# A change to a kernel

A Trainium2 kernel in raw Bass. Each change is traced through the code before it is run; then its result is given, and at the end why.

## The inputs

From the reference program:

~~~python
kernel_name = 'mk_adj_preln_d4_adj_r2_58a23c'
~~~

The reference program's inputs, by name, type and shape:

~~~text
x: float32 [8, 2048, 64]
adj: int32 [2048, 2048]
L0_gnn_W: float32 [64, 64]
L0_gnn_a: float32 [128, 1]
L0_gnn_gamma: float32 [2048]
L0_gnn_beta: float32 [2048]
L1_gnn_Wh: float32 [4, 64, 64]
L1_gnn_bh: float32 [4, 64]
L1_gnn_Wo: float32 [64, 256]
L1_gnn_bo: float32 [64]
L1_gnn_gamma: float32 [64]
L1_gnn_beta: float32 [64]
L2_gnn_weight: float32 [64, 64]
L2_gnn_query: float32 [64, 64]
L2_gnn_key_p: float32 [64, 64]
L3_gnn_W: float32 [64, 64]
L3_gnn_a: float32 [128, 1]
~~~

## The kernel

This version passes the check below. Parts that the changes do not touch are left out, as marked.

~~~python
import concourse.bass as bass
from concourse import mybir
from contextlib import ExitStack
F32 = mybir.dt.float32
F16 = mybir.dt.float16
I32 = mybir.dt.int32
ALU = mybir.AluOpType
ACT = mybir.ActivationFunctionType
AX = mybir.AxisListType
P = 128
B, N, D = 8, 2048, 64
NT = N // P
E = B * D
HEADS = 4
EPS = 1e-5
NEG = -9e15
DK = float(N) ** 0.5
NL = 16
RW = D + 2
NI = 2 + 2 * NL + 1
BY_RANK = [13, 8, 7, 7, 6, 6, 5, 5, 5, 5, 4, 4, 4, 3, 3, 2]
PLACE_OF = [8, 4, 5, 6, 7, 9, 10, 11, 12, 13, 14, 15, 3, 2, 1, 0]
SLOTS = [BY_RANK[PLACE_OF.index(t)] for t in range(NT)]
NU = 5
UNITS = [dict(heads=1, w=RW, slope=0.2, factor=1.0 / DK, add=True),
         dict(heads=HEADS, w=D, slope=None, factor=1.0, add=False),
         dict(heads=1, w=D, slope=None, factor=1.0, add=False),
         dict(heads=1, w=D, slope=0.01, factor=1.0, add=False),
         dict(heads=1, w=RW, slope=0.2, factor=1.0, add=True)]
NRB = 4
ROWBUF = [max(SLOTS[i::NRB]) * RW * B for i in range(NRB)]
AHEAD = 2
CHUNK = 6
NWB = 3
NSC = 3
NHR = 4
NPS = 4
JOB_AT = [0, NT, NT * (HEADS + 1), NT * (HEADS + 2), NT * (HEADS + 3)]
def job(u, t, h=0):
    return JOB_AT[u] + UNITS[u]["heads"] * t + h
def chunks(t):
    K = SLOTS[t]
    n = -(-K // CHUNK)
    return [(K * c // n, K * (c + 1) // n - K * c // n) for c in range(n)]
def act_part(u, n):
    return max(1, n // 4) if UNITS[u]["add"] else n // 3 if u in (1, 2) else n // 2
CHUNK_OF = {}
ACT_SIGNALS = {}
CHUNKS_BY, ACT_BY = [], []
def count_chunks():
    act = 0
    for u, un in enumerate(UNITS):
        for t in range(NT):
            if un["add"]:
                act += 1
            else:
                for h in range(un["heads"]):
                    for c, (_, n) in enumerate(chunks(t)):
                        CHUNK_OF[u, t, h, c] = len(CHUNK_OF)
                        act += act_part(u, n) > 0
                        ACT_SIGNALS[u, t, h, c] = act
            CHUNKS_BY.append(len(CHUNK_OF))
            ACT_BY.append(act)
count_chunks()
def last_chunk(u, t, h=0):
    return CHUNK_OF[u, t, h, len(chunks(t)) - 1]
TURN_OF = {(0, t): t for t in range(NT)}
for m in range(-1, NT + 10):
    for what, t in (("own", m + 1), ("next", m - 6)):
        if 0 <= t < NT:
            TURN_OF[what, t] = len(TURN_OF)
def gathered_by(g):
    return 16 * sum(SLOTS[i % NT] - 1 for i in range(g % NRB, g + 1, NRB))
def heads_job(j):
    return divmod(j, HEADS) if 0 <= j < NT * HEADS else None
H2 = -1
FAR_UNITS = ([dict(layer=0, keys=0, values=0, own=0, w=RW, slope=0.2, factor=1.0 / DK, add=True)]
             + [dict(layer=1, keys=h, values=h, own=h, w=D, slope=None, factor=1.0, add=False)
                for h in range(HEADS)]
             + [dict(layer=1, keys=H2, values=H2, own=None, w=D, slope=None, factor=1.0, add=False)]
             + [dict(layer=2, keys=0, values=1, own=2, w=D, slope=0.01, factor=1.0, add=False)]
             + [dict(layer=3, keys=0, values=0, own=0, w=RW, slope=0.2, factor=1.0, add=True)])
PROJ = [(1, RW), (HEADS, D), (3, D), (1, RW)]
BRANCHES = [[0], [1, 2, 3, 4, 5], [6], [7]]
NST, NOT = 4, 3
LAG = {0: 3, HEADS + 1: 4, HEADS + 2: 1}
PREP = 5
def stored_by(layer, slot):
    return 16 * len(range(slot, 4 * NT * (layer + 1), NST))
def far_steps(u):
    return NT + (LAG[u] + PREP - 1 if u in LAG else 5)
NV = 32
INFO_PARTS = [(0, 8), (8, 14), (14, NT)]
ROWS_ENDED = {5: [0], 6: [1], 7: [2], 8: [3], 9: [4, 5], 10: [6], 11: [7], 12: [8], 13: [9, 10], 14: [11],
              15: [12, 13, 14, 15]}
def program(nc, x, adj, L0_W, L0_a, L0_gamma, L0_beta, L1_Wh, L1_bh, L1_Wo, L1_bo, L1_gamma, L1_beta,
            L2_weight, L2_query, L2_key, L3_W, L3_a, out):
    xs = nc.dram_tensor("xs", (N, E), F32, kind="Internal").ap()
    info = nc.dram_tensor("info", (N, NI), F32, kind="Internal").ap()
    tabs = [nc.dram_tensor(f"tab{l}", (PROJ[l][0] * N, B * PROJ[l][1]), F32, kind="Internal").ap() for l in range(4)]
    h1_rows = nc.dram_tensor("h1_rows", (N, E), F32, kind="Internal").ap()
    h2_table = nc.dram_tensor("h2_table", (N, E), F32, kind="Internal").ap()
    h3_rows = nc.dram_tensor("h3_rows", (N, E), F32, kind="Internal").ap()
    finished = nc.dram_tensor("finished", (N, E), F32, kind="Internal").ap()
    tables = [tabs[0], h1_rows, h2_table, h3_rows, tabs[3]]
    ctx = ExitStack()
    with ctx:
        def sb(name, shape, dt=F32):
            return ctx.enter_context(nc.sbuf_tensor(name, shape, dt))
        def sem(name):
            return ctx.enter_context(nc.semaphore(name))
        big_w = 48512
        big = sb("big", [P, big_w])
        def taker(start):
            at = [start]
            def take(width):
                at[0] += width
                assert at[0] <= big_w, at[0]
                return big[:, at[0] - width:at[0]]
            return take
        X = big[:, 0:NT * E].rearrange("p (t e) -> p t e", t=NT)
        take = taker(NT * E)
        rowbuf = [take(w) for w in ROWBUF]
        wide_at = NT * E + sum(ROWBUF)
        wide = take(NWB * CHUNK * E)
        wbuf = wide.rearrange("p (i k e) -> p i k e", i=NWB, k=CHUNK)
        H0 = wide[:, 0:NT * E].rearrange("p (t e) -> p t e", t=NT)
        prod = take(CHUNK * E)
        work_at = wide_at + (NWB + 1) * CHUNK * E
        work = take(10 * E).rearrange("p (s e) -> p s e", s=10)
        sqn = take(2 * E).rearrange("p (s e) -> p s e", s=2)
        hring = take(NHR * E).rearrange("p (s e) -> p s e", s=NHR)
        nstage = take(NPS * 4 * RW).rearrange("p (s e) -> p s e", s=NPS)
        sc = take(NSC * BY_RANK[0] * B * HEADS).rearrange("p (s e) -> p s e", s=NSC)
        sc2 = take(BY_RANK[0] * B)
        hTo, aT, zA, zB = (work[:, 2 * i:2 * i + 2, :] for i in range(4))
        hT3 = zA
        no, na = work[:, 0:4, :], work[:, 4:6, :]
        take = taker(NT * E)
        mask = take(NT * N // 2).bitcast(F16).rearrange("p (t n) -> p t n", t=NT)
        wload = take(16 * D)
        XR = H0
        take = taker(wide_at + NT * E)
        ranked = take(N // 2).bitcast(F16)
        take = taker(wide_at + NT * E)
        later = take(4 * E // 2).bitcast(F16).rearrange("p (q s) -> p q s", q=4)
        triangle = take(2 * E).rearrange("p (i s) -> p i s", i=2)
        before, ones16 = (take(P // 2).bitcast(F16) for _ in range(2))
        onehot = take(E // 2).bitcast(F16)
        counts = take(E // 2).bitcast(F16)
        spread = take(N // 2).bitcast(F16).rearrange("p (t j) -> p t j", t=NT)
        classes, classi = take(NV), take(NV).bitcast(I32)
        take = taker(work_at)
        adjt = take(3 * N).bitcast(I32).rearrange("p (s n) -> p s n", s=3)
        places = take(N // 2).bitcast(F16)
        lists = take(NT * NL).rearrange("p (t k) -> p t k", t=NT)
        XI = take(NT * NI).rearrange("p (t e) -> p t e", t=NT)
        ones = take(P)
        cand = take(64).rearrange("p (i c) -> p i c", i=2)
        take = taker(work_at + 10 * E + 6 * E + NPS * 4 * RW)
        turned_w = take(3 * P).rearrange("p (i c) -> p i c", i=3)
        wqk = take(2 * P).rearrange("p (i c) -> p i c", i=2)
        abc = take(4 * D).rearrange("p (l o) -> p l o", l=2)
        valid = take(NT * NL).rearrange("p (t k) -> p t k", t=NT)
        junk = take(P)
        wtmp = take(D)
        xT, sqT, rT = work[:, 0:2, :], work[:, 2:4, :], work[:, 4:8, :]
        take = taker(NT * E)
        far_H = take(NT * E).rearrange("p (t e) -> p t e", t=NT)
        far_out = take(NT * E).rearrange("p (t e) -> p t e", t=NT)
        far_rows = [take(NT * RW) for _ in range(3)]
        far_kT, far_qT, far_e, far_pT, far_bias = (take(N) for _ in range(5))
        far_adj = take(N).bitcast(I32)
        stage = take(NST * E).rearrange("p (s e) -> p s e", s=NST)
        ot = take(NOT * E).rearrange("p (s e) -> p s e", s=NOT)
        aux = take(2 * E).rearrange("p (s e) -> p s e", s=2)
        hT = take(2 * E).rearrange("p (s e) -> p s e", s=2)
        sq = take(E)
        far_q, other = take(P), take(P)
        far_pairs = [take(2 * NT).rearrange("p (t c) -> p t c", c=2) for i in range(2)]
        ident = sb("ident", [P, P])
        WB = [sb("WB0", [P, 1, 2, RW]), sb("WB1", [P, HEADS, 2, D]), sb("WB2", [P, 3, 2, D]),
              sb("WB3", [P, 1, 2, RW])]
        WoB = sb("WoB", [P, HEADS, 2, D])
        MB = sb("MB", [P, HEADS + 1, 2, D])
        bh = sb("bh", [P, 2 * HEADS])
        rows64 = sb("rows64", [P, 3, D])
        centring = sb("centring", [P, P])
        averaging = sb("averaging", [P, P])
        SI = sb("SI", [P, NT, NI])
        mx = sb("mx", [P, 2, B * HEADS])
        stats = sb("stats", [P, 4, NT * B])
        sd = sb("sd", [P, NT * B])
        bn = sb("bn", [P, 2, 16])
        ln = sb("ln", [P, 4, 2 * B])
        epsc = sb("epsc", [P, 1])
        far_sum = sb("far_sum", [P, 3])
        small = sb("small", [P, 16, NT])
        flag = sb("flag", [P, 1], I32)
        placei = sb("placei", [P, NT], I32)
        iot = sb("iot", [P, NT], I32)
        gbias = SI[:, :, 2 + NL:2 + 2 * NL]
        gidx = SI[:, :, 2:2 + NL].bitcast(I32)
        gamma = SI[:, :, 0:1]
        beta = SI[:, :, 1:2]
        node = SI[:, :, 2 + 2 * NL:].bitcast(I32)
        PS = ctx.enter_context(nc.psum_tensor("PS", [P, 8 * 512], F32))
        def bank(i, n=1):
            return PS[:, i * 512:(i + n) * 512]
        tps = [bank(0), bank(1)]
        pps = [bank(2), bank(3), bank(4), bank(5)]
        wps = [bank(6), bank(7)]
        proj = pps[0:2] + wps
        C_BANK = [0, 1, 6]
        adj_loaded = [sem(f"adj_loaded{i}") for i in range(3)]
        adj_used = sem("adj_used")
        x_in = sem("x_in")
        w_in = sem("w_in")
        iota_made = sem("iota_made")
        ident_made = sem("ident_made")
        consts_made = sem("consts_made")
        triangle_made = sem("triangle_made")
        triangle_cast = sem("triangle_cast")
        onehot_made = sem("onehot_made")
        tiles_counted = sem("tiles_counted")
        counts_made = sem("counts_made")
        rank_summed = sem("rank_summed")
        place_made = sem("place_made")
        spread_made = sem("spread_made")
        places_summed = sem("places_summed")
        places_made = sem("places_made")
        places_cast = sem("places_cast")
        lists_made = sem("lists_made")
        info_scattered = sem("info_scattered")
        xc_made = sem("xc_made")
        xc_squared = sem("xc_squared")
        xvar_made = sem("xvar_made")
        xvar_logged = sem("xvar_logged")
        xvar_rooted = sem("xvar_rooted")
        h0_made = sem("h0_made")
        h0_turned = sem("h0_turned")
        bad_made = sem("bad_made")
        bad_summed = sem("bad_summed")
        flag_made = sem("flag_made")
        ordered = sem("ordered")
        w_turned = sem("w_turned")
        wqk_made = sem("wqk_made")
        w_multiplied = sem("w_multiplied")
        w_copied = sem("w_copied")
        w_terms = sem("w_terms")
        w_built = sem("w_built")
        order_done = sem("order_done")
        after_order = sem("after_order")
        scattered = sem("scattered")
        info_loaded = sem("info_loaded")
        x_part_loaded = [sem(f"x_part_loaded{i}") for i in range(4)]
        var_logged = sem("var_logged")
        bn_logged = sem("bn_logged")
        bn_affine = sem("bn_affine")
        z_logged = sem("z_logged")
        turned = sem("turned")
        turn_freed = sem("turn_freed")
        hrow_stored = [sem(f"hrow_stored{i}") for i in range(NHR)]
        half_stored = [sem(f"half_stored{i}") for i in range(NPS)]
        half_projected = sem("half_projected")
        half_staged = sem("half_staged")
        gathered = [sem(f"gathered{i}") for i in range(NRB)]
        self_loaded = [sem(f"self_loaded{i}") for i in range(NRB)]
        own_turned = sem("own_turned")
        ownT_made = sem("ownT_made")
        q_made = sem("q_made")
        q_used = sem("q_used")
        scored = sem("scored")
        exped = sem("exped")
        normed = sem("normed")
        dve_weighed = sem("dve_weighed")
        pool_weighed = sem("pool_weighed")
        act_weighed = sem("act_weighed")
        chunk_summed = sem("chunk_summed")
        summed = sem("summed")
        aggT_made = sem("aggT_made")
        z_made = sem("z_made")
        z_out = sem("z_out")
        z_added = sem("z_added")
        wo_summed = sem("wo_summed")
        h2_out = sem("h2_out")
        x_added = sem("x_added")
        beta_added = sem("beta_added")
        sum_used = sem("sum_used")
        o_scaled = sem("o_scaled")
        o_affine = sem("o_affine")
        o_relu = sem("o_relu")
        x1_added = sem("x1_added")
        mean_made = sem("mean_made")
        centred = sem("centred")
        squared = sem("squared")
        var_made = sem("var_made")
        sd_made = sem("sd_made")
        h_made = sem("h_made")
        h_turned = sem("h_turned")
        hT_made = sem("hT_made")
        attended = sem("attended")
        bn_made = sem("bn_made")
        bn_rooted = sem("bn_rooted")
        elu_in = sem("elu_in")
        elu_exped = sem("elu_exped")
        z_mean = sem("z_mean")
        z_centred = sem("z_centred")
        z_squared = sem("z_squared")
        z_var = sem("z_var")
        z_rooted = sem("z_rooted")
        x_final = sem("x_final")
        put_in_order = sem("put_in_order")
        out_stored = sem("out_stored")
        x_loaded = sem("x_loaded")
        z_leaky = sem("z_leaky")
        projected = sem("projected")
        staged = sem("staged")
        stage_stored = [sem(f"stage_stored{i}") for i in range(NST)]
        h2_stored = sem("h2_stored")
        z_turned = sem("z_turned")
        zT_made = sem("zT_made")
        wo_made = sem("wo_made")
        wo_out = sem("wo_out")
        h2_summed = sem("h2_summed")
        z_inverse = sem("z_inverse")
        z_affine = sem("z_affine")
        x1_made = sem("x1_made")
        f_sum_used = sem("f_sum_used")
        far_loaded = sem("far_loaded")
        far_adj_loaded = sem("far_adj_loaded")
        far_source = sem("far_source")
        far_turned = sem("far_turned")
        far_kT_made = sem("far_kT_made")
        far_q_made = sem("far_q_made")
        far_bias_made = sem("far_bias_made")
        far_scored = sem("far_scored")
        far_masked = sem("far_masked")
        far_p_turned = sem("far_p_turned")
        far_pT_made = sem("far_pT_made")
        far_summed = sem("far_summed")
        dve_done_far = [scored, normed, dve_weighed, q_used, sum_used, x_added, x1_added, o_scaled]
        block = ctx.enter_context(nc.Block())
        ADJ = adj.rearrange("(t p) n -> p t n", p=P)
        def bd(ap):
            return ap.rearrange("p (b d) -> p b d", d=D)
        def over_d(ap, n):
            return ap.unsqueeze(2).to_broadcast([P, n, D])
        def feature(r):
            return rows64[:, r, :].unsqueeze(1).to_broadcast([P, B, D])
        def width(u):
            return UNITS[u]["w"] * B
        def rows_of(u, t):
            return rowbuf[t % NRB][:, 0:SLOTS[t] * width(u)].rearrange("p (k e) -> p k e", e=width(u))
        def scores(u, t):
            nh, K = UNITS[u]["heads"], SLOTS[t]
            return sc[:, t % NSC, 0:nh * K * B].rearrange("p (h k b) -> p h k b", h=nh, k=K)
        def q_half(hp, h):
            lo = 4 + 2 * hp
            return bank(lo, 2).rearrange("p (q g c) -> p q g c", q=4, g=2)[:, :, h % 2, :]
        def norm_rows(l, t):
            return hring[:, (t + (0, 0, 2 * NT, 3 * NT)[l]) % NHR, :]
        def rows_free(engine, g):
            if g >= NRB:
                u, t = divmod(g - NRB, NT)
                if UNITS[u]["add"]:
                    engine.wait_ge(summed, NT * (u // 4) + t + 1)
                else:
                    engine.wait_ge(pool_weighed, CHUNKS_BY[g - NRB])
                    engine.wait_ge(act_weighed, ACT_BY[g - NRB])
        def rows_written(engine, u):
            if u in (0, 4):
                for i in range(NPS):
                    engine.wait_ge(half_stored[i], 16 * (2 * NT // NPS) * (1 if u == 0 else 2))
            else:
                for i in range(NHR):
                    engine.wait_ge(hrow_stored[i], 16 * (NT // NHR) * u)
        def ring_free(engine, k):
            if k >= 3 * NT + NHR:
                engine.wait_ge(turned, TURN_OF["next", k - NHR - 3 * NT] + 1)
            elif k >= NHR:
                engine.wait_ge(hrow_stored[k % NHR], 16 * (k // NHR))
        def table_far(u, tab):
            if tab == H2:
                return h2_table
            return tabs[FAR_UNITS[u]["layer"]][tab * N:(tab + 1) * N, :]
        def store_h2_far(sp, t):
            sp.wait_ge(h2_summed, NT * (HEADS - 2) + t + 1)
            sp.dma_start(h2_table[t * P:(t + 1) * P, :], far_H[:, t, :]).then_inc(h2_stored, 16)
# ... lines 390 to 404 left out
        def _(sp):
# ... lines 406 to 412 left out
            def store_halves(l, t):
                if 0 <= t < NT:
                    for q in range(2):
                        m = 2 * (NT * (l // 3) + t) + q
                        sp.wait_ge(half_staged, m + 1)
                        sp.dma_start(tabs[l][t * P:(t + 1) * P, q * 4 * RW:(q + 1) * 4 * RW], nstage[:, m % NPS, :])\
                          .then_inc(half_stored[m % NPS], 16)
            sp.wait_ge(scattered, 16 * NT)
            for i in range(4):
# ... lines 422 to 428 left out
                def load_self(u, t):
                    if 0 <= t < NT:
                        rows_free(sp, NT * u + t)
                        sp.dma_start(rowbuf[t % NRB][:, 0:width(u)], tables[u][t * P:(t + 1) * P, :])\
                          .then_inc(self_loaded[t % NRB], 16)
                def store_h(l, t):
                    if 0 <= t < NT:
                        k = NT * (0, 0, 2)[l] + t
                        sp.wait_ge(h_made, NT * (l - 1) + t + 1)
                        sp.dma_start(tables[2 * l - 1][t * P:(t + 1) * P, :], hring[:, k % NHR, :])\
                          .then_inc(hrow_stored[k % NHR], 16)
                def store_h2(t):
                    if 0 <= t < NT:
                        sp.wait_ge(h2_out, t + 1)
                        sp.dma_start(h2_table[t * P:(t + 1) * P, :], hring[:, (NT + t) % NHR, :])\
                          .then_inc(hrow_stored[(NT + t) % NHR], 16)
# ... lines 445 to 467 left out
            def far_away():
                def store(layer, t):
                    ng, w = PROJ[layer]
                    for q in range(4):
                        m = 4 * (NT * layer + t) + q
                        to = tabs[layer][0:ng * N, :].rearrange("(g t p) e -> t p g e", g=ng, p=P)
                        sp.wait_ge(staged, m + 1)
                        sp.dma_start(to[t, :, :, 2 * q * w:2 * (q + 1) * w],
                                     stage[:, m % NST, 0:2 * ng * w].rearrange("p (g c) -> p g c", g=ng))\
                          .then_inc(stage_stored[m % NST], 16)
                sp.wait_ge(ordered, 1)
                for i in range(NPS):
                    sp.wait_ge(half_stored[i], 16 * (2 * NT // NPS))
                for t in range(NT):
                    sp.dma_start(X[:, t, :].rearrange("p (b d) -> p b d", b=B),
# ... lines 483 to 538 left out
            def send_info(part):
                lo, hi = INFO_PARTS[part]
                pool.wait_ge(lists_made, part + 1)
                for t in range(lo, hi):
                    pool.indirect_dma_start(out=info, out_offset=bass.IndirectOffsetOnAxis(ap=placei[:, t:t + 1], axis=0),
                                            in_=XI[:, t, :], in_offset=None).then_inc(info_scattered, 16)
# ... lines 545 to 547 left out
                def gather(u, t, part=0, parts=1):
                    if 0 <= t < NT:
                        if part == 0:
                            rows_free(pool, NT * u + t)
                        w, n = width(u), SLOTS[t] - 1
                        for k in range(1 + n * part // parts, 1 + n * (part + 1) // parts):
                            pool.indirect_dma_start(
                                out=rowbuf[t % NRB][:, k * w:(k + 1) * w], out_offset=None, in_=tables[u],
                                in_offset=bass.IndirectOffsetOnAxis(ap=gidx[:, t, k - 1:k], axis=0)
                            ).then_inc(gathered[t % NRB], 16)
                def centre(l, t):
                    if 0 <= t < NT:
                        n, v = NT * (l - 1) + t, slice(B * t, B * (t + 1))
                        pool.wait_ge(mean_made, n + 1)
                        ring_free(pool, NT * (0, 0, 2, 3)[l] + t)
                        pool.tensor_tensor(bd(norm_rows(l, t)), bd(X[:, t, :]), over_d(stats[:, 1, v], B), ALU.subtract)\
                            .then_inc(centred, 1)
# ... lines 565 to 579 left out
                def add_leaky(j):
                    pool.wait_ge(z_out, j + 1)
                    pool.tensor_tensor(zA[:, j % 2, :], zA[:, j % 2, :], zB[:, j % 2, :], ALU.add).then_inc(z_added, 1)
                def finish2(m):
                    t = m - 3
                    if 0 <= t < NT:
                        pool.wait_ge(z_mean, t + 1)
                        pool.tensor_tensor(bd(no[:, t % 4, :]), bd(no[:, t % 4, :]),
                                           over_d(ln[:, 0, (t % 2) * B:(t % 2 + 1) * B], B), ALU.subtract)\
                            .then_inc(z_centred, 1)
                    t = m - 5
                    if 0 <= t < NT:
                        pool.wait_ge(o_scaled, t + 1)
                        pool.tensor_tensor(bd(no[:, t % 4, :]), bd(no[:, t % 4, :]), feature(1), ALU.mult)\
                            .then_inc(o_affine, 1)
                def put_back(t):
                    if 0 <= t < NT:
                        pool.wait_ge(x_final, t + 1)
                        pool.indirect_dma_start(out=finished, out_offset=bass.IndirectOffsetOnAxis(ap=node[:, t, :], axis=0),
                                                in_=X[:, t, :], in_offset=None).then_inc(put_in_order, 16)
                def add_beta(t):
                    pool.wait_ge(x_added, t + 1)
                    pool.tensor_tensor(bd(X[:, t, :]), bd(X[:, t, :]), feature(2), ALU.add).then_inc(beta_added, 1)
# ... lines 603 to 633 left out
                def centre(layer, t):
                    if layer < 3 and 0 <= t < NT:
                        n, v = NT * layer + t, slice(B * t, B * (t + 1))
                        pool.wait_ge(mean_made, n + 1)
                        pool.tensor_tensor(bd(far_H[:, t, :]), bd(X[:, t, :]), over_d(stats[:, 1, v], B), ALU.subtract)\
                            .then_inc(centred, 1)
# ... lines 640 to 684 left out
        def _(act):
# ... lines 686 to 737 left out
            def take_turned(to):
                k = turns[0]
                turns[0] += 1
                act.wait_ge(turned, k + 1)
                act.activation(to, bank(2 + k % 2), ACT.Copy).then_inc(turn_freed, 1)
            def halves(l, t, parts):
                if 0 <= t < NT:
                    for q in parts:
                        m = 2 * (NT * (l // 3) + t) + q
                        act.wait_ge(half_projected, m + 1)
                        if m >= NPS:
                            act.wait_ge(half_stored[m % NPS], 16 * (m // NPS))
                        b = bank(4 + q) if l == 0 else bank(7 - 6 * q)
                        act.activation(nstage[:, m % NPS, :], b[:, 0:4 * RW], ACT.Copy).then_inc(half_staged, 1)
            for s in range(NT + 6):
                halves(0, s - 5, (0, 1))
# ... lines 754 to 771 left out
            def near():
# ... lines 773 to 793 left out
                def exp(u, t):
                    if 0 <= t < NT:
                        act.wait_ge(scored, NT * u + t + 1)
                        S = sc[:, t % NSC, 0:UNITS[u]["heads"] * SLOTS[t] * B]
                        act.activation(S, S, ACT.Exp).then_inc(exped, 1)
# ... lines 799 to 816 left out
                def bn_root(t):
                    if 0 <= t < NT:
                        act.wait_ge(bn_made, t + 1)
                        act.activation(bn[:, t % 2, 8:9], bn[:, t % 2, 7:8], ACT.Ln, bias=epsc[:, 0:1])\
                           .then_inc(bn_logged, 1)
                        act.wait_ge(bn_logged, t + 1)
                        act.activation(bn[:, t % 2, 9:10], bn[:, t % 2, 8:9], ACT.Exp, scale=-0.5).then_inc(bn_rooted, 1)
                def bn_out(t):
                    if 0 <= t < NT:
                        act.wait_ge(bn_affine, t + 1)
                        if t >= 4:
                            act.wait_ge(x_added, t - 3)
                        act.activation(no[:, t % 4, :], bank(t % 4), ACT.Identity, scale=bn[:, t % 2, 10:11],
                                       bias=bn[:, t % 2, 11:12]).then_inc(attended, 1)
                def elu_exp(t):
                    if 0 <= t < NT:
                        act.wait_ge(elu_in, t + 1)
                        act.activation(na[:, t % 2, :], na[:, t % 2, :], ACT.Exp).then_inc(elu_exped, 1)
# ... lines 835 to 948 left out
                def elu_exp(u, i):
                    if u == 0 and 2 <= i <= NT + 1:
                        t = i - 2
                        act.wait_ge(elu_in, t + 1)
                        act.activation(aux[:, t % 2, :], aux[:, t % 2, :], ACT.Exp).then_inc(elu_exped, 1)
# ... lines 954 to 983 left out
                def attend_far(u):
                    kw = 2 if FAR_UNITS[u]["add"] else D
                    with act.Fori(0, B) as b:
                        act.wait_ge(far_kT_made, B * u + b + 1)
                        with act.Fori(0, NT) as t:
                            n = NT * (B * u + b) + t
                            act.wait_ge(far_scored, n + 1)
                            act.activation(far_q[0:kw, :], far_qT[0:kw, bass.ds(t * P, P)], ACT.Copy)\
                               .then_inc(far_q_made, 1)
                            act.wait_ge(far_masked, n + 1)
                            act.activation(far_e, far_e, ACT.Exp, bias=far_sum[:, 2:3],
                                           accum_out=far_sum[:, 0:1]).then_inc(exped, 1)
# ... lines 996 to 1012 left out
        def _(pe):
# ... lines 1014 to 1052 left out
            def blocks(w):
                return w.rearrange("p i c -> p (i c)")
            def turn(to, rows):
                for q in range(4):
                    mm = pe.transpose(to[:, q * P:(q + 1) * P], rows[:, q * P:(q + 1) * P], ident[:, :])
                return mm
            def turn_in_ring(rows):
                k = turns[0]
                turns[0] += 1
                if k >= 2:
                    pe.wait_ge(turn_freed, k - 1)
                return turn(bank(2 + k % 2), rows).then_inc(turned, 1)
            def half(l, t, q, hT_):
                m = 2 * (NT * (l // 3) + t) + q
                b = bank(4 + q) if l == 0 else bank(7 - 6 * q)
                if t >= 1:
                    pe.wait_ge(half_staged, m - 1)
                for i in range(2):
                    mm = pe.matmul(b[:, i * 2 * RW:(i + 1) * 2 * RW], hT_[:, (2 * q + i) * P:(2 * q + i + 1) * P],
                                   blocks(WB[l][:, 0, :, :]), start=True, stop=True)
                mm.then_inc(half_projected, 1)
# ... lines 1074 to 1101 left out
            def near():
                def add_up(u, t, h=0):
# ... lines 1104 to 1109 left out
                    if UNITS[u]["add"]:
# ... lines 1111 to 1113 left out
                        K = SLOTS[t]
# ... lines 1115 to 1137 left out
                def queries(t, hp):
                    if hp == 0:
                        pe.wait_ge(ownT_made, t + 1)
                    if t >= 1:
                        pe.wait_ge(q_used, 2 * (t - 1) + hp + 1)
                    for q in range(4):
                        mm = pe.matmul(bank(4 + 2 * hp + q // 2)[:, (q % 2) * 256:(q % 2 + 1) * 256],
                                       hTo[:, t % 2, q * P:(q + 1) * P],
                                       MB[:, 2 * hp:2 * hp + 2, :, :].rearrange("p g i c -> p (g i c)"),
                                       start=True, stop=True)
                    mm.then_inc(q_made, 1)
                def back_to_rows(j):
                    pe.wait_ge(z_added, j + 1)
                    h = j % HEADS
                    if h == 0 and j > 0:
                        pe.wait_ge(h2_out, j // HEADS)
                    for q in range(4):
                        mm = pe.matmul(bank(1)[:, q * P:(q + 1) * P], zA[:, j % 2, q * P:(q + 1) * P],
                                       blocks(WoB[:, h, :, :]), start=(h == 0 and q == 0),
                                       stop=(h == HEADS - 1 and q == 3))
                    mm.then_inc(wo_summed, 1)
# ... lines 1159 to 1333 left out
        def _(dve):
            done = [order_done, 0]
            def run(ins):
                done[1] += 1
                ins.then_inc(done[0], 1)
                dve.wait_ge(done[0], done[1])
            def tell(ins, to, value):
                ins.then_inc(to, 1)
                dve.wait_ge(to, value)
# ... lines 1343 to 1378 left out
            run(dve.tensor_copy(XI[:, :, NI - 1].bitcast(I32), iot[:, :]))
            run(dve.memset(XI[:, :, 2 + NL:3 + NL], 0.0))
            run(dve.memset(cap, float(BY_RANK[-1])))
            dve.wait_ge(rank_summed, 1)
            earlier = triangle[:, 0, :]
            run(dve.tensor_tensor(earlier, bank(1), onehot, ALU.mult))
            run(dve.tensor_reduce(rank, earlier.rearrange("p (v t) -> p t v", v=NV), AX.X, ALU.add))
            run(dve.tensor_scalar(place, rank, float(P * PLACE_OF[0]), None, ALU.add))
            for r in range(1, NT):
                further = PLACE_OF[r] - PLACE_OF[r - 1] - 1
                if further:
                    run(dve.tensor_scalar(tmp, rank, float(P * r), float(P * further), ALU.is_ge, ALU.mult))
# ... lines 1391 to 1403 left out
            def end_row(t):
                dve.wait_ge(xvar_rooted, t + 1)
                tell(dve.scalar_tensor_tensor(H0[:, t, :], bank(C_BANK[t % 3]), 0.0, rT[:, t % 4, :], ALU.max, ALU.mult),
                     h0_made, t + 1)
            for c in range(NT):
# ... lines 1409 to 1414 left out
                for part, (lo, hi) in enumerate(INFO_PARTS):
                    if c == hi - 1:
                        run(dve.tensor_scalar(valid[:, lo:hi, :], lists[:, lo:hi, :], 0.0, None, ALU.is_gt))
                        run(dve.tensor_scalar(lists[:, lo:hi, :], lists[:, lo:hi, :], -1.0, 0.0, ALU.add, ALU.max))
                        run(dve.tensor_copy(XI[:, lo:hi, 2:2 + NL].bitcast(I32), lists[:, lo:hi, :]))
                        tell(dve.tensor_scalar(XI[:, lo:hi, 3 + NL:2 + 2 * NL], valid[:, lo:hi, 0:NL - 1], -NEG, NEG,
                                               ALU.mult, ALU.add), lists_made, part + 1)
                for t in ROWS_ENDED.get(c, []):
                    end_row(t)
            run(dve.tensor_reduce(nvalid, valid[:, :, :], AX.X, ALU.add))
            run(dve.tensor_tensor(bad, deg, cap, ALU.is_gt))
            run(dve.tensor_scalar(tmp, diag, 1.0, None, ALU.is_lt))
# ... lines 1427 to 1433 left out
            def near():
# ... lines 1435 to 1468 left out
                def divide(u, t):
                    if 0 <= t < NT:
                        nh, K, S = UNITS[u]["heads"], SLOTS[t], scores(u, t)
                        total = mx[:, 1, 0:nh * B].rearrange("p (h b) -> p h b", h=nh)
                        dve.wait_ge(exped, NT * u + t + 1)
                        run(dve.tensor_reduce(total, S.rearrange("p h k b -> p h b k"), AX.X, ALU.add))
                        run(dve.reciprocal(total, total))
                        tell(dve.tensor_tensor(S, S, total.unsqueeze(2).to_broadcast([P, nh, K, B]), ALU.mult),
                             normed, NT * u + t + 1)
                def rows_here(u, t):
                    g = NT * u + t
                    if t >= NSC:
                        dve.wait_ge(pool_weighed, CHUNKS_BY[g - NSC])
                        dve.wait_ge(act_weighed, ACT_BY[g - NSC])
                    dve.wait_ge(gathered[t % NRB], gathered_by(g))
                    dve.wait_ge(self_loaded[t % NRB], 16 * (g // NRB + 1))
                def add_terms(u, t):
                    if 0 <= t < NT:
                        K = SLOTS[t]
                        rows_here(u, t)
                        rows = rows_of(u, t).rearrange("p k (b c) -> p k b c", b=B)
                        run(dve.tensor_tensor(scores(u, t)[:, 0, :, :], rows[:, :, :, D],
                                              rows[:, 0, :, D + 1].unsqueeze(1).to_broadcast([P, K, B]), ALU.add))
                        lower(u, t)
                def weigh(u, t):
                    if 0 <= t < NT:
                        n = SLOTS[t] - act_part(u, SLOTS[t])
                        v = rows_of(u, t)[:, 0:n, :].rearrange("p k (b c) -> p k b c", b=B)[:, :, :, 0:D]
                        tell(dve.tensor_tensor(v, v, scores(u, t)[:, 0, 0:n, :].unsqueeze(3).to_broadcast([P, n, B, D]),
                                               ALU.mult), dve_weighed, NT * (u // 4) + t + 1)
                def multiply(u, t, h, k, n):
                    rows = rows_of(u, t)[:, k:k + n, :]
                    pr = prod[:, 0:n * E].rearrange("p (k e) -> p k e", k=n)
                    if u == 1:
                        return dve.tensor_tensor(pr.rearrange("p k (q c) -> p k q c", q=4),
                                                 rows.rearrange("p k (q c) -> p k q c", q=4),
                                                 q_half(h // 2, h).unsqueeze(1).to_broadcast([P, n, 4, 2 * D]), ALU.mult)
                    mine = bank(4 + t % (4 if u == 2 else 2))
                    return dve.tensor_tensor(pr, rows, mine.unsqueeze(1).to_broadcast([P, n, E]), ALU.mult)
                def reduce(u, t, h, k, n):
                    run(dve.tensor_reduce(scores(u, t)[:, h, k:k + n, :].rearrange("p k b -> p (k b)"),
                                          bd(prod[:, 0:n * E]), AX.X, ALU.add))
                def bn_stats(t):
                    if 0 <= t < NT:
                        b = bn[:, t % 2, :]
                        dve.wait_ge(summed, t + 1)
                        run(dve.bn_stats(b[:, 0:6], bank(t % 4)))
                        tell(dve.bn_aggr(b[:, 6:8], b[:, 0:6]), bn_made, t + 1)
                def bn_scale(t):
                    if 0 <= t < NT:
                        b = bn[:, t % 2, :]
                        dve.wait_ge(bn_rooted, t + 1)
                        if t >= 2:
                            dve.wait_ge(attended, t - 1)
                        run(dve.tensor_tensor(b[:, 10:11], b[:, 9:10], gamma[:, t, :], ALU.mult))
                        run(dve.tensor_tensor(b[:, 12:13], b[:, 6:7], b[:, 10:11], ALU.mult))
                        tell(dve.tensor_tensor(b[:, 11:12], beta[:, t, :], b[:, 12:13], ALU.subtract), bn_affine, t + 1)
                def elu_low(t):
                    if 0 <= t < NT:
                        o = no[:, t % 4, :]
                        dve.wait_ge(attended, t + 1)
                        dve.wait_ge(h0_turned, t + 1)
                        run(dve.tensor_tensor(o, bank(4 + t % 4), o, ALU.add))
                        tell(dve.tensor_scalar(na[:, t % 2, :], o, 0.0, None, ALU.min), elu_in, t + 1)
                def elu_add(t):
                    if 0 <= t < NT:
                        o = no[:, t % 4, :]
                        run(dve.scalar_tensor_tensor(X[:, t, :], o, 0.0, X[:, t, :], ALU.max, ALU.add))
                        dve.wait_ge(elu_exped, t + 1)
                        tell(dve.scalar_tensor_tensor(X[:, t, :], na[:, t % 2, :], -1.0, X[:, t, :], ALU.add, ALU.add),
                             x_added, t + 1)
# ... lines 1540 to 1650 left out
                def output(u, t):
                    if u <= HEADS:
                        dve.wait_ge(attended, NT * u + t + 1)
                    return ot[:, (NT * u + t) % NOT, :]
# ... lines 1655 to 1696 left out
                def finish(u, i):
                    if u == 0:
                        finish0(i)
                    elif u == HEADS + 1:
                        finish1(i)
                    elif u > HEADS and 1 <= i <= NT:
                        t = i - 1
                        o = output(u, t)
                        if u == HEADS + 2:
                            tell(dve.tensor_tensor(X[:, t, :], o, X[:, t, :], ALU.add), f_sum_used, NT + t + 1)
                        else:
                            tell(dve.scalar_tensor_tensor(X[:, t, :], o, 0.0, X[:, t, :], ALU.max, ALU.add), x_final, t + 1)
# ... lines 1709 to 1718 left out
                        def chain(ins, before):
                            at[0] += 1
                            ins.then_inc(done, 1)
                            dve.wait_ge(done, before + at[0])
# ... lines 1723 to 1800 left out
W_LOADS = 16 * (2 * (4 + 2 + 3) + 2 + 2 + 3)
_INS = ['x', 'adj', 'L0_gnn_W', 'L0_gnn_a', 'L0_gnn_gamma', 'L0_gnn_beta', 'L1_gnn_Wh', 'L1_gnn_bh', 'L1_gnn_Wo',
        'L1_gnn_bo', 'L1_gnn_gamma', 'L1_gnn_beta', 'L2_gnn_weight', 'L2_gnn_query', 'L2_gnn_key_p', 'L3_gnn_W',
        'L3_gnn_a']
def kernel(**inputs):
# ... lines 1806 to 1811 left out
    for name in _INS:
        a = _np.ascontiguousarray(inputs[name])
        arrays[f"in_{name}"] = a
        args.append(nc.dram_tensor(f"in_{name}", a.shape, _mybir.dt.from_np(a.dtype), kind="ExternalInput").ap())
    args.append(nc.dram_tensor("out_0", (B, N, D), _mybir.dt.float32, kind="ExternalOutput").ap())
# ... lines 1817 to 1820 left out
~~~

## The check

Each version is built for the chip and then run in the instruction-level simulator with its race detector on. The run must end, and the outputs must be finite and agree with the reference within bounds. A version can fail by a data race, a semaphore race, a deadlock, NaN or inf, wrong values, a read of memory that it has not written, or a refusal by the build. The simulator fills memory that was never written with NaN and refuses most reads of bytes that still belong to an earlier tile.

## Change 1, to the kernel above

~~~diff
--- before.py
+++ after.py
@@ -19,7 +19,7 @@
 RW = D + 2
 NI = 2 + 2 * NL + 1
 BY_RANK = [13, 8, 7, 7, 6, 6, 5, 5, 5, 5, 4, 4, 4, 3, 3, 2]
-PLACE_OF = [8, 4, 5, 6, 7, 9, 10, 11, 12, 13, 14, 15, 3, 2, 1, 0]
+PLACE_OF = [8, 7, 6, 9, 5, 10, 3, 4, 11, 12, 2, 13, 14, 1, 15, 0]
 SLOTS = [BY_RANK[PLACE_OF.index(t)] for t in range(NT)]
 NU = 5
 UNITS = [dict(heads=1, w=RW, slope=0.2, factor=1.0 / DK, add=True),
@@ -109,7 +109,7 @@
             return ctx.enter_context(nc.sbuf_tensor(name, shape, dt))
         def sem(name):
             return ctx.enter_context(nc.semaphore(name))
-        big_w = 48512
+        big_w = 48544
         big = sb("big", [P, big_w])
         def taker(start):
             at = [start]
@@ -127,12 +127,12 @@
         H0 = wide[:, 0:NT * E].rearrange("p (t e) -> p t e", t=NT)
         prod = take(CHUNK * E)
         work_at = wide_at + (NWB + 1) * CHUNK * E
-        work = take(10 * E).rearrange("p (s e) -> p s e", s=10)
+        work = take(8 * E).rearrange("p (s e) -> p s e", s=8)
         sqn = take(2 * E).rearrange("p (s e) -> p s e", s=2)
         hring = take(NHR * E).rearrange("p (s e) -> p s e", s=NHR)
-        nstage = take(NPS * 4 * RW).rearrange("p (s e) -> p s e", s=NPS)
         sc = take(NSC * BY_RANK[0] * B * HEADS).rearrange("p (s e) -> p s e", s=NSC)
         sc2 = take(BY_RANK[0] * B)
+        nstage = take(NPS * 4 * RW).rearrange("p (s e) -> p s e", s=NPS)
         hTo, aT, zA, zB = (work[:, 2 * i:2 * i + 2, :] for i in range(4))
         hT3 = zA
         no, na = work[:, 0:4, :], work[:, 4:6, :]
@@ -157,11 +157,10 @@
         XI = take(NT * NI).rearrange("p (t e) -> p t e", t=NT)
         ones = take(P)
         cand = take(64).rearrange("p (i c) -> p i c", i=2)
-        take = taker(work_at + 10 * E + 6 * E + NPS * 4 * RW)
+        valid = take(NT * NL).rearrange("p (t k) -> p t k", t=NT)
         turned_w = take(3 * P).rearrange("p (i c) -> p i c", i=3)
         wqk = take(2 * P).rearrange("p (i c) -> p i c", i=2)
         abc = take(4 * D).rearrange("p (l o) -> p l o", l=2)
-        valid = take(NT * NL).rearrange("p (t k) -> p t k", t=NT)
         junk = take(P)
         wtmp = take(D)
         xT, sqT, rT = work[:, 0:2, :], work[:, 2:4, :], work[:, 4:8, :]
~~~

### Trace

1. The hunks in order.
 - `PLACE_OF` is permuted, which changes `SLOTS`, `ROWBUF`, `CHUNK_OF`, the chunk counts, the gather counts and the `place` loop.
 - `big_w` goes from 48512 to 48544.
 - `work` loses two of its ten slots, and `nstage` moves behind `sc2`.
 - `valid` moves behind `cand`; `turned_w`, `wqk`, `abc`, `junk` and `wtmp` follow it, and the separate `taker` is gone.

2. `PLACE_OF` holds each of 0..15 once. `SLOTS` becomes [2,3,4,5,5,6,7,8,13,7,6,5,5,4,4,3]. The maxima by `t % 4` are 13, 7, 7 and 8, which is 35 against 33 before. So `rowbuf` takes 35*528 = 18480 words, and `wide_at` is 26672.

3. Does the place formula survive steps that go down? The start is rank + 128*8. Each `further` adds 128*(PLACE_OF[r]-PLACE_OF[r-1]-1) where `rank >= P*r`. The terms telescope to 128*(PLACE_OF[r]-r). For r=1 the step is -2, for r=15 it is -16, and rank 1920 gives 1920-1920 = 0. The printed `tmp` accepts negative factors, and small integers are exact in fp32. The addition to `place` and the rest of `cap` are left out. This closes for the printed part.

4. Do the counts follow? `gathered_by`, `CHUNKS_BY`, `ACT_BY` and `last_chunk` are all computed from `SLOTS`. Tile 7 now has K=8 (two chunks of 4), tile 8 keeps 13 (4, 4, 5), and tile 0 keeps 2. The multiset of K is unchanged, so no chunk exceeds `CHUNK` and no new `act_part` arises. In `rowbuf[3]`, tile 7 needs 8*528, the exact new size. `rows_free` still names tile g-4. No count is left behind.

5. Do the takes fit? `work_at` = 26672+12288 = 38960. `work` ends at 43056, `sqn` at 44080, `hring` at 46128, `sc` at 47376, `sc2` at 47480 and `nstage` at 48536, below 48544. The order-phase chain is `adjt` 45104, `places` 46128, `lists` 46384, `XI` 46944, `ones` 47072, `cand` 47136, `valid` 47392, `turned_w` 47776, `wqk` 48032, `abc` 48288, `junk` 48416 and `wtmp` 48480. The far chain starts at `NT*E` and ends at 46496. Every assert holds.

6. Does SBUF hold it? `big` is 194176 bytes per partition. The other `sb` tensors add 4549 words, 18196 bytes, for a total of 212372. The Trainium skill's SBUF page leaves about 208 KiB, 212992 bytes, after the descriptor scratch. About 620 bytes remain, and padding the odd sizes to 32 bytes costs about 108. It fits.

7. Are slots 8 and 9 of `work` still named? `zB` ends at slot 7, `na` at 5 and `rT` at 7. The printed names stay within eight.

8. Does `nstage` now cross live data? Before, it lay at 46096..47152, between `cand` and `turned_w`. Now 47480..48536 covers most of `turned_w` and all of `wqk`, `abc`, `junk` and `wtmp`. ACT writes it in `halves(0, s - 5, (0, 1))` while the order phase still runs. `valid`, read by DVE in that phase, ends at 47392 and stays clear. For the others, the write follows `act.wait_ge(half_projected, m + 1)`, and that matmul reads `WB[0]`, the product of the weight preparation. Whether `MB` and the last read of `junk` are also finished by then rests on left-out lines. The printed order shows no access after it.

9. Does `sc` now cross live data? It spans 46128..47376, over `lists`, `XI`, `ones`, `cand` and most of `valid`. The first near write is in `add_terms`, after `rows_here` waits on gathers. Those use `gidx` from `SI`, which comes from the scattered `info`. So the `XI` reads are finished, and the DVE's own `valid` reads come earlier in its `run` sequence.

10. Does `hring` cross live data? It covers the tail of `adjt` and all of `places`, which are order-phase tiles; near norm rows need `X` after the ordering. `xT`, `sqT` and `rT` keep the same offsets relative to `adjt`. The `mask` and `wload` end at 25600 lies inside `rowbuf[3]`, 22448..26672, whose first fill by `load_self` is placed behind `sp.wait_ge(flag_made, 1)`.

11. Do the late `nstage` writes for layer 3 touch `sc2`? `sc2` ends at 47480, where `nstage` begins. For the far branch, `nstage` lies above 46496, and `far_away` waits on every `half_stored` as well.

12. No fault follows from the printed lines. The riskiest access is the ACT write of `nstage` over the weight scratch, held by `act.wait_ge(half_projected, m + 1)` behind the use of `WB[0]`. A race there, through an unseen late reader of `junk` or `wqk`, is the residual risk. The forecast is a pass.

Verdict before the run: it passes the check (chance of passing: 71 in 100).

### Result

The version passed the check. It also gave the right result on a Trainium2 chip.

## Why change 1 passed

A near version was refused by the build:

~~~text
AssertionError: ran out of SBUF while allocating tensor stats (dt.float32[128, 4, 128]); need 2048B, have 448B (base=228896, top=229344)
  line 1817, in kernel: program(nc, *args)
  line 192, in program: stats = sb("stats", [P, 4, NT * B])
  line 109, in sb: return ctx.enter_context(nc.sbuf_tensor(name, shape, dt))
~~~

From that version to this one:

~~~diff
--- before.py
+++ after.py
@@ -110,5 +110,5 @@
         def sem(name):
             return ctx.enter_context(nc.semaphore(name))
-        big_w = 49568
+        big_w = 48544
         big = sb("big", [P, big_w])
         def taker(start):
@@ -128,10 +128,10 @@
         prod = take(CHUNK * E)
         work_at = wide_at + (NWB + 1) * CHUNK * E
-        work = take(10 * E).rearrange("p (s e) -> p s e", s=10)
+        work = take(8 * E).rearrange("p (s e) -> p s e", s=8)
         sqn = take(2 * E).rearrange("p (s e) -> p s e", s=2)
         hring = take(NHR * E).rearrange("p (s e) -> p s e", s=NHR)
-        nstage = take(NPS * 4 * RW).rearrange("p (s e) -> p s e", s=NPS)
         sc = take(NSC * BY_RANK[0] * B * HEADS).rearrange("p (s e) -> p s e", s=NSC)
         sc2 = take(BY_RANK[0] * B)
+        nstage = take(NPS * 4 * RW).rearrange("p (s e) -> p s e", s=NPS)
         hTo, aT, zA, zB = (work[:, 2 * i:2 * i + 2, :] for i in range(4))
         hT3 = zA
@@ -158,9 +158,8 @@
         ones = take(P)
         cand = take(64).rearrange("p (i c) -> p i c", i=2)
-        take = taker(work_at + 10 * E + 6 * E + NPS * 4 * RW)
+        valid = take(NT * NL).rearrange("p (t k) -> p t k", t=NT)
         turned_w = take(3 * P).rearrange("p (i c) -> p i c", i=3)
         wqk = take(2 * P).rearrange("p (i c) -> p i c", i=2)
         abc = take(4 * D).rearrange("p (l o) -> p l o", l=2)
-        valid = take(NT * NL).rearrange("p (t k) -> p t k", t=NT)
         junk = take(P)
         wtmp = take(D)
~~~

The easiest place to break was SBUF space. The new `PLACE_OF` puts K=8 on tile 7, so `ROWBUF` goes from 33 to 35 rows of 528 words. That is 1056 more words, and 48512+1056 = 49568 is exactly the near version's `big_w`.

Its build stopped at `stats` with 448 bytes left; 2048 were needed. From `stats` to `iot` the code asks for 4116 bytes, or 4192 if each tensor is rounded to 32 (likely). This version drops two unused slots with `work = take(8 * E)`. That returns 1024 words, 4096 bytes, so 4544 are left and about 352 stay spare. The rule, that all tensors must fit below `top=229344`, comes from the message.

The price is overlay. `nstage` (47480..48536) now lies on the weight scratch, and `sc` (46128..47376) on `lists` and `XI`. `valid`, read by DVE late in the order phase, was moved to end at 47392, below `nstage`. ACT writes `nstage` only after `act.wait_ge(half_projected, m + 1)`, whose matmul reads `WB[0]`. The lines that finish the rest of the weight scratch are left out, so that part rests on the simulator run with its race detector.

The trace in hindsight. The forecast was right. Step 6 decided it: the total fits, and the near version's message confirms that space was the tight point. Its margin is off, though. "About 620 bytes remain", less 108 for padding, gives 512; the message gives 448+4096-4192 = 352 with the same rounding. The slot list, the takes and the overlays of steps 2, 4, 5, 8 and 9 recount correctly.

Step 8 did not close its suspicion. It rested on left-out lines for `MB`, `junk` and `wqk`, as step 3 did for the rest of `place`. Step 9 did not mention `sc2`, which now lies on the first 88 words of `turned_w`. The simulator pass settles these doubts for the simulated run only; the chip run gave the right result but proves no ordering.

To carry over. When a reordering enlarges a buffer in a nearly full SBUF plan, add up every later allocation in bytes with its rounding. Then check each region moved to win the space back against the last reader of what it now covers.
